# A change to a kernel

A Trainium2 kernel in Tile for eight cores. Each change is traced through the code before it is run; then its result is given, and at the end why.

## The inputs

From the reference program:

~~~python
kernel_name = 'mk_decoder_preln_d1_seqx_r4_d61a82'
~~~

The reference program's inputs, by name, type and shape, before any split over the cores:

~~~text
x: bfloat16 [8, 100, 256]
ctx_768: bfloat16 [8, 361, 192]
L0_attn_a_logit: bfloat16 [256]
L0_attn_W_dx: bfloat16 [272, 256]
L0_attn_b_dx: bfloat16 [256]
L0_attn_W_x: bfloat16 [272, 256]
L0_attn_b_x: bfloat16 [256]
L0_attn_W_gx: bfloat16 [256, 256]
L0_attn_b_gx: bfloat16 [256]
L0_attn_W_ga: bfloat16 [256, 256]
L0_attn_b_ga: bfloat16 [256]
L0_attn_W_o: bfloat16 [256, 256]
L0_attn_b_o: bfloat16 [256]
L0_xattn_Wq: bfloat16 [256, 256]
L0_xattn_bq: bfloat16 [256]
L0_xattn_Wk: bfloat16 [192, 256]
L0_xattn_bk: bfloat16 [256]
L0_xattn_Wv: bfloat16 [192, 256]
L0_xattn_bv: bfloat16 [256]
L0_xattn_Wo: bfloat16 [256, 256]
L0_xattn_bo: bfloat16 [256]
L0_ffn_Wg: bfloat16 [256, 8]
L0_ffn_bg: bfloat16 [8]
L0_ffn_W1: bfloat16 [8, 256, 1024]
L0_ffn_b1: bfloat16 [8, 1024]
L0_ffn_W2: bfloat16 [8, 1024, 256]
L0_ffn_b2: bfloat16 [8, 256]
~~~

## The kernel

This version passes the check below.

~~~python
import numpy as np
import ml_dtypes
import concourse.bass as bass
from concourse import mybir
AF = mybir.ActivationFunctionType
OP = mybir.AluOpType
AX = mybir.AxisListType
BF = mybir.dt.bfloat16
F32 = mybir.dt.float32
U32 = mybir.dt.uint32
T = 100
D = 256
KV = 361
DC = 192
ET = mybir.EngineType
H = 8
E = 8
F = 1024
CAP = 240
GROUPS = [list(range(8))]
def input_shard_spec():
    ax = ("core_a", "core_b", "hbm")
    return {"x": (ax, None, None), "ctx_768": (ax, None, None)}
def _consts():
    c = np.zeros((128, 456), np.float32)
    c[:, 0:128] = np.eye(128)
    for t in range(T):
        c[:t, 128 + t] = 1.0
    pos = np.arange(T)[:, None]
    div = np.exp(np.arange(0, 16, 2) * (-np.log(10000.0) / 16))
    pe = np.zeros((T, 16))
    pe[:, 0::2] = np.sin(pos * div)
    pe[:, 1::2] = np.cos(pos * div)
    c[0:16, 228:328] = pe.T / 100.0
    c[16:18, 228:328] = 1.0
    c[:, 328:456] = 1.0
    return c.astype(ml_dtypes.bfloat16)
def _rank_masks():
    m = np.zeros((8, 8, T), np.float32)
    for p in range(8):
        m[p, :p, :] = 1.0
    return m.astype(ml_dtypes.bfloat16)
def kernel(tc, ins, outs):
    nc = tc.nc
    out = outs[0]
    w = {k.replace("L0_", ""): v for k, v in ins.items()}
    cst_d = nc.inline_tensor(_consts(), name="cst_tab")
    msk_d = nc.inline_tensor(_rank_masks(), name="msk_tab")
    order = tc.manual_schedule(engines={ET.PE, ET.Activation, ET.DVE, ET.SP, ET.Pool})
    with tc.sbuf_pool(name="sb", bufs=1) as sb, tc.psum_pool(name="ps", bufs=1) as pp, order:
        def S(shape, dt=BF, name=None):
            return sb.tile(shape, dt, name=name)
        def P(bank, shape, dt=F32, name=None):
            return pp.tile(shape, dt, name=name, offset=bank * 2048)
        def mm(o, l, r, start, stop, **kw):
            return nc.tensor.matmul(o, l, r, start=start, stop=stop, **kw)
        def col(v):
            return v[:].rearrange("(a p) -> p a", p=128)
        def row(v):
            return v[:].rearrange("(a n) -> a n", a=1)
        zt = S([128, 512], BF, "zt")
        nc.vector.memset(zt[:], 0.0)
        eps = S([T, 1], F32, "eps")
        nc.vector.memset(eps[:], 1e-5)
        half = S([128, 1], F32, "half")
        nc.vector.memset(half[:], 0.5)
        nhalf = S([128, 1], F32, "nhalf")
        nc.vector.memset(nhalf[:], -0.5)
        quart = S([128, 1], F32, "quart")
        nc.vector.memset(quart[:], 0.25)
        x_sb = S([T, D], BF, "x_sb")
        nc.sync.dma_start(out=x_sb[:], in_=w["x"][0])
        cst = S([128, 456], BF, "cst")
        nc.scalar.dma_start(out=cst[:], in_=cst_d[:])
        ident = cst[:, 0:128]
        strict = cst[:T, 128:228]
        pe17 = cst[:17, 228:328]
        pe18 = cst[:18, 228:328]
        ones = cst[:, 328:456]
        def load2(eng, name, rows, cols, p=128):
            t = S([p, rows // p, cols], BF, name + "_sb")
            eng.dma_start(out=t[:], in_=w[name][0:rows, :].rearrange("(a p) c -> p a c", p=p))
            return t
        brow = S([1, 1032], BF, "brow")
        Wx = load2(nc.sync, "attn_W_x", 256, 256)
        al = S([128, 2], BF, "al")
        nc.scalar.dma_start(out=al[:], in_=col(w["attn_a_logit"]))
        Wk = load2(nc.sync, "xattn_Wk", 192, 256, 96)
        nc.scalar.dma_start(out=brow[:, 0:256], in_=row(w["attn_b_gx"]))
        Wq = load2(nc.sync, "xattn_Wq", 256, 256)
        nc.scalar.dma_start(out=brow[:, 256:512], in_=row(w["attn_b_ga"]))
        Wgx = load2(nc.sync, "attn_W_gx", 256, 256)
        Wga = load2(nc.sync, "attn_W_ga", 256, 256)
        ctx = S([128, 3, DC], BF, "ctx")
        nc.sync.dma_start(out=ctx[:, 0:2, :], in_=w["ctx_768"][0, 0:256, :].rearrange("(a p) c -> p a c", p=128))
        nc.sync.dma_start(out=ctx[:105, 2, :], in_=w["ctx_768"][0, 256:361, :])
        Wdx = load2(nc.sync, "attn_W_dx", 256, 256)
        Wo_r = load2(nc.sync, "attn_W_o", 256, 256)
        Wv = load2(nc.sync, "xattn_Wv", 192, 256, 96)
        Wo = load2(nc.sync, "xattn_Wo", 256, 256)
        W1, W2 = [None] * E, [None] * E
        def load_w1(e):
            W1[e] = S([128, 2, F], BF, f"W1_{e}")
            nc.sync.dma_start(out=W1[e][:], in_=w["ffn_W1"][e].rearrange("(a p) f -> p a f", p=128))
        def load_w2(e, parts=1):
            W2[e] = S([128, 8, D], BF, f"W2_{e}")
            n = 8 // parts
            for q in range(parts):
                nc.sync.dma_start(out=W2[e][:, q * n:(q + 1) * n, :],
                                  in_=w["ffn_W2"][e][q * n * 128:(q + 1) * n * 128, :].rearrange("(a p) d -> p a d", p=128))
        load_w1(0)
        Wg = load2(nc.sync, "ffn_Wg", 256, E)
        load_w2(0)
        for e in range(1, E - 2):
            load_w1(e)
            load_w2(e)
        load_w1(E - 2)
        load_w1(E - 1)
        load_w2(E - 2)
        load_w2(E - 1, 2)
        wxa = S([17, 256], BF, "wxa")
        nc.gpsimd.dma_start(out=wxa[0:16, :], in_=w["attn_W_x"][256:272, :])
        nc.gpsimd.dma_start(out=wxa[16:17, :], in_=row(w["attn_b_x"]))
        wd = P(7, [128, 512], F32, "warm_ps")
        def warm(n, cols=512):
            for _ in range(n):
                mm(wd[:, :cols], zt[:, :128], zt[:, :cols], True, True)
        def stats(src, nm):
            st = S([T, 6], F32, nm + "_st")
            nc.vector.bn_stats(st[:], src)
            mv = S([T, 2], F32, nm + "_mv")
            nc.vector.bn_aggr(mv[:], st[:])
            return mv
        def rstd_act(mv, nm):
            lv = S([T, 1], F32, nm + "_lv")
            nc.scalar.activation(lv[:], mv[:, 1:2], AF.Sqrt, bias=eps[:])
            rs = S([T, 1], F32, nm + "_rs")
            nc.vector.reciprocal(rs[:], lv[:])
            return rs
        def apply(src, mv, rs, nm):
            o = S([T, D], BF, nm)
            nc.vector.tensor_scalar(o[:], src, mv[:, 0:1], rs[:], OP.subtract, OP.mult)
            return o
        def transpose2(src, bank, nm):
            tp = P(bank, [128, 2, T], BF, nm + "_tp")
            for j in range(2):
                nc.tensor.transpose(tp[:, j, :], src[:, j * 128:(j + 1) * 128], ident[:T, :T])
            dst = S([128, 2, T], BF, nm + "_T")
            nc.vector.tensor_copy(dst[:], tp[:])
            return dst
        warm(8)
        mv1 = stats(x_sb[:], "ln1")
        rs1 = S([T, 1], F32, "ln1_rs")
        lv1 = S([T, 1], F32, "lv1")
        nc.gpsimd.tensor_scalar(lv1[:], mv1[:, 1:2], 1e-5, None, OP.add)
        nc.gpsimd.tensor_tensor(rs1[:], lv1[:], nhalf[:T, :], OP.pow)
        xn1 = apply(x_sb[:], mv1, rs1, "xn1")
        tha = S([128, 2], F32, "tha")
        nc.scalar.activation(tha[:], al[:], AF.Tanh, scale=0.5)
        aexph = S([128, 2], F32, "aexph")
        nc.gpsimd.tensor_scalar(aexph[:], tha[:], 0.25, 0.25, OP.mult, OP.add)
        sx2 = S([128, 2], F32, "sx2")
        nc.gpsimd.tensor_tensor(sx2[:], aexph[:], aexph[:], OP.mult)
        nc.gpsimd.tensor_scalar(sx2[:], sx2[:], -4.0, 1.0, OP.mult, OP.add)
        sxh = S([128, 2], F32, "sxh")
        nc.gpsimd.tensor_scalar(sx2[:], sx2[:], 0.0, None, OP.max)
        nc.gpsimd.tensor_tensor(sxh[:], sx2[:], half[:].to_broadcast([128, 2]), OP.pow)
        wda = S([18, 256], BF, "wda")
        nc.gpsimd.dma_start(out=wda[0:16, :], in_=w["attn_W_dx"][256:272, :])
        nc.gpsimd.dma_start(out=wda[16:17, :], in_=row(w["attn_b_dx"]))
        nc.gpsimd.dma_start(out=wda[17:18, :], in_=row(w["attn_b_o"]))
        bqT = S([128, 2], BF, "bqT")
        nc.gpsimd.dma_start(out=bqT[:], in_=col(w["xattn_bq"]))
        bvT = S([128, 2], BF, "bvT")
        nc.gpsimd.dma_start(out=bvT[:], in_=col(w["xattn_bv"]))
        nc.gpsimd.dma_start(out=brow[:, 512:768], in_=row(w["xattn_bo"]))
        nc.gpsimd.dma_start(out=brow[:, 768:776], in_=row(w["ffn_bg"]))
        vb1 = S([64, 128], BF, "vb1")
        nc.gpsimd.dma_start(out=vb1[:], in_=w["ffn_b1"][:, :].rearrange("e (a p) -> (e a) p", p=128))
        b2 = S([E, D], BF, "b2")
        nc.gpsimd.dma_start(out=b2[:], in_=w["ffn_b2"][:, :])
        msk = S([8, T], BF, "msk")
        pid = nc.gpsimd.partition_id()
        nc.gpsimd.dma_start(out=msk[:], in_=msk_d[bass.ds(pid, 1), :, :].rearrange("a r t -> (a r) t"))
        identf = S([128, 128], F32, "identf")
        nc.gpsimd.tensor_copy(identf[:], ident)
        wqTp = P(5, [128, 2, 256], BF, "wqTp")
        for a in range(2):
            for b in range(2):
                nc.tensor.transpose(wqTp[:, b, a * 128:(a + 1) * 128], Wq[:, a, b * 128:(b + 1) * 128], ident)
        wkTp = P(6, [128, 2, DC], BF, "wkTp")
        for a in range(2):
            for b in range(2):
                nc.tensor.transpose(wkTp[:, b, a * 96:(a + 1) * 96], Wk[:, a, b * 128:(b + 1) * 128], ident[:96, :96])
        wqT = S([128, 2, 256], BF, "wqT")
        nc.scalar.copy(wqT[:], wqTp[:])
        wkT = S([128, 2, DC], BF, "wkT")
        nc.scalar.copy(wkT[:], wkTp[:])
        xT1 = transpose2(xn1, 1, "x1")
        xhp = P(2, [128, 2, T], F32, "xhp")
        for j in range(2):
            cs = slice(j * 128, (j + 1) * 128)
            mm(xhp[:, j, :], wxa[:, cs], pe17, True, False)
            mm(xhp[:, j, :], Wx[:, 0, cs], xT1[:, 0, :], False, False)
            mm(xhp[:, j, :], Wx[:, 1, cs], xT1[:, 1, :], False, True)
        xh = S([128, 2, T], BF, "xh")
        nc.vector.tensor_tensor(xh[:], xhp[:], sxh[:].unsqueeze(2).to_broadcast([128, 2, T]), OP.mult)
        xh32 = S([128, 2, T], F32, "xh32")
        for j in range(2):
            nc.scalar.mul(xh32[:, j, :], xhp[:, j, :], sxh[:, j:j + 1])
        Ap = P(5, [96, 2, 256], F32, "Ap")
        for a in range(2):
            for j in range(2):
                mm(Ap[:, a, :], wkT[:, j, a * 96:(a + 1) * 96], wqT[:, j, :], j == 0, j == 1)
        sc = float(1.0 / np.sqrt(32.0))
        Ahi = S([96, 2, 256], BF, "Ahi")
        Alo = S([96, 2, 256], BF, "Alo")
        gp = P(3, [128, 4, T], F32, "gp")
        for g, Wt in enumerate((Wgx, Wga)):
            for j in range(2):
                o = gp[:, g * 2 + j, :]
                mm(o, brow[:, g * 256 + j * 128:g * 256 + (j + 1) * 128], ones[0:1, :T], True, False)
                mm(o, Wt[:, 0, j * 128:(j + 1) * 128], xh[:, 0, :], False, False)
                mm(o, Wt[:, 1, j * 128:(j + 1) * 128], xh[:, 1, :], False, True)
        nc.vector.tensor_scalar(Ahi[:], Ap[:], sc, None, OP.mult)
        th = S([128, 4, T], F32, "th")
        nc.scalar.activation(th[:], gp[:], AF.Tanh, scale=0.5)
        ag = S([128, 2, T], F32, "ag")
        nc.vector.scalar_tensor_tensor(ag[:], th[:, 2:4, :], 1.0, aexph[:].unsqueeze(2).to_broadcast([128, 2, T]), OP.add, OP.mult)
        a2 = S([128, 2, T], F32, "a2")
        nc.vector.tensor_tensor(a2[:], ag[:], ag[:], OP.mult)
        om = S([128, 2, T], F32, "om")
        nc.scalar.activation(om[:], a2[:], AF.Sqrt, bias=quart[:], scale=-0.25)
        xg = S([128, 2, T], F32, "xg")
        nc.vector.scalar_tensor_tensor(xg[:], th[:, 0:2, :], 1.0, xh32[:], OP.add, OP.mult)
        rows = [128, 128, 105]
        cTp = P(6, [96, 2, 384], BF, "cTp")
        for a in range(2):
            for t in range(3):
                n = rows[t]
                nc.tensor.transpose(cTp[:, a, t * 128:t * 128 + n], ctx[:n, t, a * 96:(a + 1) * 96], ident[:n, :n])
        cT = S([96, 2, KV], BF, "cT")
        ap_ = P(4, [T, D], F32, "attn_ps")
        mm(ap_[:], pe18, wda[:], True, False)
        mm(ap_[:], xT1[:, 0, :], Wdx[:, 0, :], False, False)
        mm(ap_[:], xT1[:, 1, :], Wdx[:, 1, :], False, False)
        nc.vector.scalar_tensor_tensor(Alo[:], Ap[:], sc, Ahi[:], OP.mult, OP.subtract)
        nc.vector.tensor_tensor(xg[:], om[:], xg[:], OP.mult)
        nc.scalar.copy(cT[:], cTp[:, :, 0:KV])
        hs = S([128, 2, T], BF, "hs")
        for j in range(2):
            nc.vector.tensor_tensor_scan(hs[:, j, :], ag[:, j, :], xg[:, j, :], 0.0, OP.mult, OP.add)
        up = P(6, [96, 2], F32, "up")
        for a in range(2):
            for j in range(2):
                mm(up[:, a:a + 1], wkT[:, j, a * 96:(a + 1) * 96], bqT[:, j:j + 1], j == 0, j == 1)
        u = S([96, 2], BF, "u")
        nc.scalar.mul(u[:], up[:], sc)
        wvTp = P(0, [128, 2, DC], BF, "wvTp")
        for a in range(2):
            for b in range(2):
                nc.tensor.transpose(wvTp[:, b, a * 96:(a + 1) * 96], Wv[:, a, b * 128:(b + 1) * 128], ident[:96, :96])
        wvT = S([128, 2, DC], BF, "wvT")
        nc.scalar.copy(wvT[:], wvTp[:])
        Mhi = S([128, 2, KV], BF, "Mhi")
        Mlo = S([128, 2, KV], BF, "Mlo")
        mps = []
        for j in range(2):
            mp = P(5 + j, [128, KV], F32, f"mp{j}")
            mps.append(mp)
            js = slice(j * 128, (j + 1) * 128)
            mm(mp[:], Ahi[:, 0, js], cT[:, 0, :], True, False)
            mm(mp[:], Ahi[:, 1, js], cT[:, 1, :], False, False)
            mm(mp[:], Alo[:, 0, js], cT[:, 0, :], False, False)
            mm(mp[:], Alo[:, 1, js], cT[:, 1, :], False, True)
            if j == 0:
                mm(ap_[:], hs[:, 0, :], Wo_r[:, 0, :], False, False)
                mm(ap_[:], hs[:, 1, :], Wo_r[:, 1, :], False, True)
        x1 = S([T, D], F32, "x1")
        nc.vector.scalar_tensor_tensor(x1[:], ap_[:], 0.5, x_sb[:], OP.mult, OP.add)
        for j in range(2):
            nc.scalar.copy(Mhi[:, j, :], mps[j][:])
        mv2 = stats(x1[:], "ln2")
        rs2 = rstd_act(mv2, "ln2")
        xn2 = apply(x1[:], mv2, rs2, "xn2")
        Bp = P(0, [96, 2, 256], F32, "Bp")
        for a in range(2):
            for j in range(2):
                mm(Bp[:, a, :], wvT[:, j, a * 96:(a + 1) * 96], Wo[:, j, :], j == 0, j == 1)
        Bm = S([96, 2, 256], BF, "Bm")
        nc.scalar.copy(Bm[:], Bp[:])
        sp = P(2, [T, KV], F32, "sp")
        for a in range(2):
            mm(sp[:], u[:, a:a + 1].to_broadcast([96, T]), cT[:, a, :], a == 0, False)
        xT2 = transpose2(xn2, 1, "x2")
        for j in range(2):
            nc.vector.tensor_tensor(Mlo[:, j, :], mps[j][:], Mhi[:, j, :], OP.subtract)
        for m in (Mhi, Mlo):
            for j in range(2):
                mm(sp[:], xT2[:, j, :], m[:, j, :], False, m is Mlo and j == 1)
        bop = P(4, [T, D], F32, "bop")
        mm(bop[:], ones[0:1, :T], brow[:, 512:768], True, False)
        for j in range(2):
            mm(bop[:], bvT[:, j:j + 1].to_broadcast([128, T]), Wo[:, j, :], False, j == 1)
        VW = S([128, 3, D], BF, "VW")
        vps = [P(5, [128, 2, D], F32, "vp01"), P(6, [128, D], F32, "vp2")]
        for t in range(3):
            n = rows[t]
            o = vps[0][:n, t, :] if t < 2 else vps[1][:n, :]
            for a in range(2):
                mm(o, cT[:, a, t * 128:t * 128 + n], Bm[:, a, :], a == 0, a == 1)
        nmax = S([T, 1], F32, "nmax")
        nc.vector.tensor_reduce(nmax[:], sp[:], AX.X, OP.max, negate=True)
        pr = S([T, KV], BF, "pr")
        ssum = S([T, 1], F32, "ssum")
        nc.scalar.activation(pr[:], sp[:], AF.Exp, bias=nmax[:], accum_out=ssum[:])
        x1b = S([T, D], F32, "x1b")
        nc.vector.tensor_tensor(x1b[:], bop[:], x1[:], OP.add)
        nc.scalar.copy(VW[:, 0:2, :], vps[0][:])
        nc.scalar.copy(VW[:105, 2, :], vps[1][:105, :])
        rsum = S([T, 1], F32, "rsum")
        nc.vector.reciprocal(rsum[:], ssum[:])
        pTp = P(1, [128, 3, T], BF, "pTp")
        pT = S([128, 3, T], BF, "pT")
        for t in range(3):
            n = rows[t]
            nc.tensor.transpose(pTp[:n, t, :], pr[:, t * 128:t * 128 + n], ident[:T, :T])
        nc.vector.tensor_copy(pT[:, 0:2, :], pTp[:, 0:2, :])
        nc.vector.tensor_copy(pT[:105, 2, :], pTp[:105, 2, :])
        b1p = P(0, [128, 64], BF, "b1p")
        nc.tensor.transpose(b1p[:], vb1[:], ident[:64, :64])
        op_ = P(3, [T, D], F32, "xo_ps")
        for t in range(3):
            n = rows[t]
            mm(op_[:], pT[:n, t, :], VW[:n, t, :], t == 0, t == 2)
        rp = P(0, [128, 2, 8], F32, "rp")
        mm(rp[:, 0, :], ones, Wg[:, 0, :], True, False)
        mm(rp[:, 0, :], ones, Wg[:, 1, :], False, True)
        mm(rp[:T, 1, :], ones[0:1, :T], brow[:, 768:776], True, True)
        b1 = S([128, 64], F32, "b1")
        nc.vector.tensor_copy(b1[:], b1p[:])
        x2 = S([T, D], F32, "x2")
        nc.vector.scalar_tensor_tensor(x2[:], op_[:], rsum[:], x1b[:], OP.mult, OP.add)
        mv3 = stats(x2[:], "ln3")
        Wgc = S([128, 2, E], F32, "Wgc")
        nc.vector.scalar_tensor_tensor(Wgc[:], rp[:, 0:1, :].to_broadcast([128, 2, E]), -1.0 / D, Wg[:], OP.mult, OP.add)
        bgb = S([T, E], F32, "bgb")
        nc.vector.tensor_copy(bgb[:], rp[:T, 1, :])
        x2tp = P(2, [128, 2, T], F32, "x2tp")
        for j in range(2):
            nc.tensor.transpose(x2tp[:, j, :], x2[:, j * 128:(j + 1) * 128], identf[:T, :T])
        rs3 = rstd_act(mv3, "ln3")
        x2T = S([128, 2, T], F32, "x2T")
        nc.scalar.copy(x2T[:], x2tp[:])
        xn3 = apply(x2[:], mv3, rs3, "xn3")
        xT3 = transpose2(xn3, 1, "x3")
        lp = P(0, [T, E], F32, "lp")
        for j in range(2):
            mm(lp[:], x2T[:, j, :], Wgc[:, j, :], j == 0, j == 1)
        lg = S([T, E], F32, "lg")
        nc.vector.scalar_tensor_tensor(lg[:], lp[:], rs3[:], bgb[:], OP.mult, OP.add)
        top = S([T, 8], F32, "top")
        nc.vector.max(top[:], lg[:])
        oh = S([T, 2, E], BF, "oh")
        for k in range(2):
            nc.vector.tensor_scalar(oh[:, k, :], lg[:], top[:, k:k + 1], None, OP.is_equal)
        ohf = oh[:].rearrange("t k e -> t (k e)")
        dl = S([T, 1], F32, "dl")
        nc.vector.tensor_tensor(dl[:], top[:, 0:1], top[:, 1:2], OP.subtract)
        hps, hhs = {}, {}
        def w1(e):
            hps[e] = [P(4 + 2 * (e % 2) + b, [128, 4, T], F32, f"hp{e}_{b}") for b in range(2)]
            for f in range(8):
                o = hps[e][f // 4][:, f % 4, :]
                for j in range(2):
                    mm(o, W1[e][:, j, f * 128:(f + 1) * 128], xT3[:, j, :], j == 0, j == 1)
        def gelu(e):
            hh = S([128, 8, T], BF, f"h{e}")
            hhs[e] = hh
            z = S([128, 4, T], F32, f"z{e}")
            nc.vector.tensor_tensor(z[:], hps[e][1][:], b1[:, e * 8 + 4:e * 8 + 8].unsqueeze(2).to_broadcast([128, 4, T]), OP.add)
            for f in range(4):
                nc.scalar.activation(hh[:, f, :], hps[e][0][:, f, :], AF.Gelu_apprx_tanh, bias=b1[:, e * 8 + f:e * 8 + f + 1])
            nc.scalar.activation(hh[:, 4:8, :], z[:], AF.Gelu_apprx_tanh)
        yps = {}
        def w2t(e):
            yps[e] = P(2 + e % 2, [128, 2, T], F32, f"yp{e}")
            for j in range(2):
                for f in range(8):
                    mm(yps[e][:, j, :], W2[e][:, f, j * 128:(j + 1) * 128], hhs[e][:, f, :], f == 0, f == 7)
        w1(0)
        cp = P(0, [1, 16], F32, "cp")
        mm(cp[:], ones[:T, 0:1], ohf, True, True)
        cmine = S([1, 16], BF, "cmine")
        nc.vector.tensor_copy(cmine[:], cp[:])
        gelu(0)
        call = S([8, 16], BF, "call")
        with tc.collective(replica_groups=GROUPS, shared_outs=[call[:]], sems=1) as cc:
            (recv,) = cc.sems
            inc = cc.remote_dma_broadcast_einops(call[:], cmine[:], remote_sem=recv, repeat="R p f -> S (R p) f")
            cc.wait_inc(recv, inc, acquire=[call[:]])
        thg = S([T, 1], F32, "thg")
        nc.scalar.activation(thg[:], dl[:], AF.Tanh, scale=0.5)
        gv = S([T, 2], F32, "gv")
        nc.vector.tensor_scalar(gv[:, 0:1], thg[:], 0.5, 0.5, OP.mult, OP.add)
        nc.vector.tensor_scalar(gv[:, 1:2], thg[:], -0.5, 0.5, OP.mult, OP.add)
        ohg = S([T, 2, E], F32, "ohg")
        nc.vector.tensor_tensor(ohg[:], oh[:], gv[:].unsqueeze(2).to_broadcast([T, 2, E]), OP.mult)
        w1(1)
        gelu(1)
        w2t(0)
        pos = P(0, [T, 2, E], F32, "pos")
        posf = pos[:].rearrange("t k e -> t (k e)")
        mm(posf, strict, ohf, True, False)
        mm(posf, msk[:], call[:], False, False)
        mm(pos[:, 1, :], ones[0:8, :T], call[:, 0:8], False, True)
        gk = S([T, 2, E], F32, "gk")
        nc.vector.scalar_tensor_tensor(gk[:], pos[:], float(CAP) - 0.5, ohg[:], OP.is_lt, OP.mult)
        gs = S([T, E], F32, "gs")
        nc.vector.tensor_tensor(gs[:], gk[:, 0, :], gk[:, 1, :], OP.add)
        gsb = S([T, E], BF, "gsb")
        nc.vector.tensor_copy(gsb[:], gs[:])
        w1(2)
        gbp = [P(b, [128, 4, T], F32, f"gbp{b}") for b in range(2)]
        for e in range(E - 1):
            mm(gbp[e // 4][:, e % 4, :], gsb[:, e:e + 1].to_broadcast([T, 128]), ident[:T, :T], True, True)
        gB = S([128, E, T], F32, "gB")
        nc.vector.tensor_copy(gB[:, 0:4, :], gbp[0][:])
        nc.vector.tensor_copy(gB[:, 4:7, :], gbp[1][:, 0:3, :])
        gelu(2)
        accT = S([128, 2, T], F32, "accT")
        def yacc(e):
            g = gB[:, e:e + 1, :].to_broadcast([128, 2, T])
            if e == 0:
                nc.vector.tensor_tensor(accT[:], yps[e][:], g, OP.mult)
                return
            t = S([128, 2, T], F32, f"yt{e}")
            nc.vector.tensor_tensor(t[:], yps[e][:], g, OP.mult)
            nc.vector.tensor_tensor(accT[:], accT[:], t[:], OP.add)
        yacc(0)
        w2t(1)
        yacc(1)
        gTp = P(0, [E, T], BF, "gTp")
        nc.tensor.transpose(gTp[:], gsb[:], ident[:T, :T])
        gT = S([E, T], BF, "gT")
        nc.vector.tensor_copy(gT[:], gTp[:])
        acc = S([T, D], F32, "acc")
        for e in range(3, E):
            w1(e)
            gelu(e)
            w2t(e - 1)
            if e == 3:
                bp = P(1, [T, D], F32, "bp")
                mm(bp[:], gT[:], b2[:], True, True)
                nc.vector.tensor_tensor(acc[:], bp[:], x2[:], OP.add)
            yacc(e - 1)
        yp7 = P(1, [T, D], F32, "yp7")
        l = E - 1
        for f in range(4):
            mm(yp7[:], hhs[l][:, f, :], W2[l][:, f, :], f == 0, False)
        acp = P(0, [T, 2, 128], F32, "acp")
        for j in range(2):
            nc.tensor.transpose(acp[:, j, :], accT[:, j, :], identf[:])
        for f in range(4, 8):
            mm(yp7[:], hhs[l][:, f, :], W2[l][:, f, :], False, f == 7)
        accb = S([T, D], F32, "accb")
        nc.vector.tensor_tensor(accb[:], acp[:].rearrange("t a c -> t (a c)"), acc[:], OP.add)
        fin = S([T, D], BF, "fin")
        nc.vector.scalar_tensor_tensor(fin[:], yp7[:], gs[:, l:l + 1], accb[:], OP.mult, OP.add)
        every = S([T, 8, D], BF, "every")
        with tc.collective(replica_groups=GROUPS, shared_outs=[every[:]], sems=1) as cc:
            (recv,) = cc.sems
            inc = cc.remote_dma_broadcast_einops(every[:], fin[:], remote_sem=recv, repeat="R p f -> S p R f")
            cc.wait_inc(recv, inc, acquire=[every[:]])
        nc.sync.dma_start(out=out[:, :, :].rearrange("b t d -> t b d"), in_=every[:])
~~~

## The check

Each version is built for the chip and then run in the instruction-level simulator with its race detector on. The run must end, and the outputs must be finite and agree with the reference within bounds. A version can fail by a data race, a semaphore race, a deadlock, NaN or inf, wrong values, a read of memory that it has not written, or a refusal by the build. The simulator fills memory that was never written with NaN and refuses most reads of bytes that still belong to an earlier tile. Tile gives a tile its slot at its first write; tiles of one tag take their slots in the order in which the code first writes them, while other ready work may be reordered; a deadlock over slots is found when the kernel is built.

## Change 1, to the kernel above

~~~diff
--- before.py
+++ after.py
@@ -68,49 +68,56 @@
         nc.vector.memset(nhalf[:], -0.5)
         quart = S([128, 1], F32, "quart")
         nc.vector.memset(quart[:], 0.25)
+        brow = S([128, 776], BF, "brow")
+        nc.vector.memset(brow[:], 0.0)
+        wxa = S([128, 256], BF, "wxa")
+        nc.vector.memset(wxa[:], 0.0)
+        wda = S([128, 256], BF, "wda")
+        nc.vector.memset(wda[:], 0.0)
         x_sb = S([T, D], BF, "x_sb")
         nc.sync.dma_start(out=x_sb[:], in_=w["x"][0])
         cst = S([128, 456], BF, "cst")
         nc.scalar.dma_start(out=cst[:], in_=cst_d[:])
         ident = cst[:, 0:128]
         strict = cst[:T, 128:228]
-        pe17 = cst[:17, 228:328]
-        pe18 = cst[:18, 228:328]
+        pet = cst[:, 228:328]
         ones = cst[:, 328:456]
         def load2(eng, name, rows, cols, p=128):
             t = S([p, rows // p, cols], BF, name + "_sb")
             eng.dma_start(out=t[:], in_=w[name][0:rows, :].rearrange("(a p) c -> p a c", p=p))
             return t
-        brow = S([1, 1032], BF, "brow")
+        W1 = [S([128, 2, F], BF, f"W1_{e}") for e in range(E)]
+        W2 = [S([128, 8, D], BF, f"W2_{e}") for e in range(E)]
+        def load_w1(e):
+            nc.sync.dma_start(out=W1[e][:], in_=w["ffn_W1"][e].rearrange("(a p) f -> p a f", p=128))
+        def load_w2(e, parts=1):
+            n = 8 // parts
+            for q in range(parts):
+                nc.sync.dma_start(out=W2[e][:, q * n:(q + 1) * n, :],
+                                  in_=w["ffn_W2"][e][q * n * 128:(q + 1) * n * 128, :].rearrange("(a p) d -> p a d", p=128))
         Wx = load2(nc.sync, "attn_W_x", 256, 256)
         al = S([128, 2], BF, "al")
         nc.scalar.dma_start(out=al[:], in_=col(w["attn_a_logit"]))
-        Wk = load2(nc.sync, "xattn_Wk", 192, 256, 96)
-        nc.scalar.dma_start(out=brow[:, 0:256], in_=row(w["attn_b_gx"]))
-        Wq = load2(nc.sync, "xattn_Wq", 256, 256)
-        nc.scalar.dma_start(out=brow[:, 256:512], in_=row(w["attn_b_ga"]))
         Wgx = load2(nc.sync, "attn_W_gx", 256, 256)
         Wga = load2(nc.sync, "attn_W_ga", 256, 256)
+        nc.sync.dma_start(out=brow[0:1, 0:256], in_=row(w["attn_b_gx"]))
+        nc.sync.dma_start(out=brow[0:1, 256:512], in_=row(w["attn_b_ga"]))
+        Wk = load2(nc.sync, "xattn_Wk", 192, 256, 96)
+        Wq = load2(nc.sync, "xattn_Wq", 256, 256)
         ctx = S([128, 3, DC], BF, "ctx")
         nc.sync.dma_start(out=ctx[:, 0:2, :], in_=w["ctx_768"][0, 0:256, :].rearrange("(a p) c -> p a c", p=128))
         nc.sync.dma_start(out=ctx[:105, 2, :], in_=w["ctx_768"][0, 256:361, :])
         Wdx = load2(nc.sync, "attn_W_dx", 256, 256)
         Wo_r = load2(nc.sync, "attn_W_o", 256, 256)
+        load_w1(0)
+        vb1 = S([64, 128], BF, "vb1")
+        nc.sync.dma_start(out=vb1[:], in_=w["ffn_b1"][:, :].rearrange("e (a p) -> (e a) p", p=128))
         Wv = load2(nc.sync, "xattn_Wv", 192, 256, 96)
+        Wg = load2(nc.sync, "ffn_Wg", 256, E)
         Wo = load2(nc.sync, "xattn_Wo", 256, 256)
-        W1, W2 = [None] * E, [None] * E
-        def load_w1(e):
-            W1[e] = S([128, 2, F], BF, f"W1_{e}")
-            nc.sync.dma_start(out=W1[e][:], in_=w["ffn_W1"][e].rearrange("(a p) f -> p a f", p=128))
-        def load_w2(e, parts=1):
-            W2[e] = S([128, 8, D], BF, f"W2_{e}")
-            n = 8 // parts
-            for q in range(parts):
-                nc.sync.dma_start(out=W2[e][:, q * n:(q + 1) * n, :],
-                                  in_=w["ffn_W2"][e][q * n * 128:(q + 1) * n * 128, :].rearrange("(a p) d -> p a d", p=128))
-        load_w1(0)
-        Wg = load2(nc.sync, "ffn_Wg", 256, E)
         load_w2(0)
+        b2 = S([E, D], BF, "b2")
+        nc.sync.dma_start(out=b2[:], in_=w["ffn_b2"][:, :])
         for e in range(1, E - 2):
             load_w1(e)
             load_w2(e)
@@ -118,9 +125,10 @@
         load_w1(E - 1)
         load_w2(E - 2)
         load_w2(E - 1, 2)
-        wxa = S([17, 256], BF, "wxa")
         nc.gpsimd.dma_start(out=wxa[0:16, :], in_=w["attn_W_x"][256:272, :])
         nc.gpsimd.dma_start(out=wxa[16:17, :], in_=row(w["attn_b_x"]))
+        nc.gpsimd.dma_start(out=wda[0:16, :], in_=w["attn_W_dx"][256:272, :])
+        nc.gpsimd.dma_start(out=wda[16:17, :], in_=row(w["attn_b_dx"]))
         wd = P(7, [128, 512], F32, "warm_ps")
         def warm(n, cols=512):
             for _ in range(n):
@@ -154,36 +162,35 @@
         lv1 = S([T, 1], F32, "lv1")
         nc.gpsimd.tensor_scalar(lv1[:], mv1[:, 1:2], 1e-5, None, OP.add)
         nc.gpsimd.tensor_tensor(rs1[:], lv1[:], nhalf[:T, :], OP.pow)
-        xn1 = apply(x_sb[:], mv1, rs1, "xn1")
         tha = S([128, 2], F32, "tha")
         nc.scalar.activation(tha[:], al[:], AF.Tanh, scale=0.5)
         aexph = S([128, 2], F32, "aexph")
-        nc.gpsimd.tensor_scalar(aexph[:], tha[:], 0.25, 0.25, OP.mult, OP.add)
+        nc.vector.tensor_scalar(aexph[:], tha[:], 0.25, 0.25, OP.mult, OP.add)
         sx2 = S([128, 2], F32, "sx2")
-        nc.gpsimd.tensor_tensor(sx2[:], aexph[:], aexph[:], OP.mult)
-        nc.gpsimd.tensor_scalar(sx2[:], sx2[:], -4.0, 1.0, OP.mult, OP.add)
+        nc.vector.scalar_tensor_tensor(sx2[:], aexph[:], -4.0, aexph[:], OP.mult, OP.mult)
+        nc.vector.tensor_scalar(sx2[:], sx2[:], 1.0, 0.0, OP.add, OP.max)
         sxh = S([128, 2], F32, "sxh")
-        nc.gpsimd.tensor_scalar(sx2[:], sx2[:], 0.0, None, OP.max)
         nc.gpsimd.tensor_tensor(sxh[:], sx2[:], half[:].to_broadcast([128, 2]), OP.pow)
-        wda = S([18, 256], BF, "wda")
-        nc.gpsimd.dma_start(out=wda[0:16, :], in_=w["attn_W_dx"][256:272, :])
-        nc.gpsimd.dma_start(out=wda[16:17, :], in_=row(w["attn_b_dx"]))
+        xn1 = apply(x_sb[:], mv1, rs1, "xn1")
         nc.gpsimd.dma_start(out=wda[17:18, :], in_=row(w["attn_b_o"]))
         bqT = S([128, 2], BF, "bqT")
         nc.gpsimd.dma_start(out=bqT[:], in_=col(w["xattn_bq"]))
         bvT = S([128, 2], BF, "bvT")
         nc.gpsimd.dma_start(out=bvT[:], in_=col(w["xattn_bv"]))
-        nc.gpsimd.dma_start(out=brow[:, 512:768], in_=row(w["xattn_bo"]))
-        nc.gpsimd.dma_start(out=brow[:, 768:776], in_=row(w["ffn_bg"]))
-        vb1 = S([64, 128], BF, "vb1")
-        nc.gpsimd.dma_start(out=vb1[:], in_=w["ffn_b1"][:, :].rearrange("e (a p) -> (e a) p", p=128))
-        b2 = S([E, D], BF, "b2")
-        nc.gpsimd.dma_start(out=b2[:], in_=w["ffn_b2"][:, :])
+        nc.gpsimd.dma_start(out=brow[0:1, 512:768], in_=row(w["xattn_bo"]))
+        nc.gpsimd.dma_start(out=brow[0:1, 768:776], in_=row(w["ffn_bg"]))
         msk = S([8, T], BF, "msk")
         pid = nc.gpsimd.partition_id()
         nc.gpsimd.dma_start(out=msk[:], in_=msk_d[bass.ds(pid, 1), :, :].rearrange("a r t -> (a r) t"))
         identf = S([128, 128], F32, "identf")
         nc.gpsimd.tensor_copy(identf[:], ident)
+        xT1 = transpose2(xn1, 1, "x1")
+        xhp = P(2, [128, 2, T], F32, "xhp")
+        for j in range(2):
+            cs = slice(j * 128, (j + 1) * 128)
+            mm(xhp[:, j, :], wxa[:, cs], pet, True, False)
+            mm(xhp[:, j, :], Wx[:, 0, cs], xT1[:, 0, :], False, False)
+            mm(xhp[:, j, :], Wx[:, 1, cs], xT1[:, 1, :], False, True)
         wqTp = P(5, [128, 2, 256], BF, "wqTp")
         for a in range(2):
             for b in range(2):
@@ -196,18 +203,18 @@
         nc.scalar.copy(wqT[:], wqTp[:])
         wkT = S([128, 2, DC], BF, "wkT")
         nc.scalar.copy(wkT[:], wkTp[:])
-        xT1 = transpose2(xn1, 1, "x1")
-        xhp = P(2, [128, 2, T], F32, "xhp")
-        for j in range(2):
-            cs = slice(j * 128, (j + 1) * 128)
-            mm(xhp[:, j, :], wxa[:, cs], pe17, True, False)
-            mm(xhp[:, j, :], Wx[:, 0, cs], xT1[:, 0, :], False, False)
-            mm(xhp[:, j, :], Wx[:, 1, cs], xT1[:, 1, :], False, True)
         xh = S([128, 2, T], BF, "xh")
         nc.vector.tensor_tensor(xh[:], xhp[:], sxh[:].unsqueeze(2).to_broadcast([128, 2, T]), OP.mult)
         xh32 = S([128, 2, T], F32, "xh32")
         for j in range(2):
             nc.scalar.mul(xh32[:, j, :], xhp[:, j, :], sxh[:, j:j + 1])
+        gp = P(3, [128, 4, T], F32, "gp")
+        for g, Wt in enumerate((Wgx, Wga)):
+            for j in range(2):
+                o = gp[:, g * 2 + j, :]
+                mm(o, brow[:, g * 256 + j * 128:g * 256 + (j + 1) * 128], ones[:, :T], True, False)
+                mm(o, Wt[:, 0, j * 128:(j + 1) * 128], xh[:, 0, :], False, False)
+                mm(o, Wt[:, 1, j * 128:(j + 1) * 128], xh[:, 1, :], False, True)
         Ap = P(5, [96, 2, 256], F32, "Ap")
         for a in range(2):
             for j in range(2):
@@ -215,14 +222,8 @@
         sc = float(1.0 / np.sqrt(32.0))
         Ahi = S([96, 2, 256], BF, "Ahi")
         Alo = S([96, 2, 256], BF, "Alo")
-        gp = P(3, [128, 4, T], F32, "gp")
-        for g, Wt in enumerate((Wgx, Wga)):
-            for j in range(2):
-                o = gp[:, g * 2 + j, :]
-                mm(o, brow[:, g * 256 + j * 128:g * 256 + (j + 1) * 128], ones[0:1, :T], True, False)
-                mm(o, Wt[:, 0, j * 128:(j + 1) * 128], xh[:, 0, :], False, False)
-                mm(o, Wt[:, 1, j * 128:(j + 1) * 128], xh[:, 1, :], False, True)
-        nc.vector.tensor_scalar(Ahi[:], Ap[:], sc, None, OP.mult)
+        nc.gpsimd.tensor_scalar(Ahi[:], Ap[:], sc, None, OP.mult)
+        nc.gpsimd.scalar_tensor_tensor(Alo[:], Ap[:], sc, Ahi[:], OP.mult, OP.subtract)
         th = S([128, 4, T], F32, "th")
         nc.scalar.activation(th[:], gp[:], AF.Tanh, scale=0.5)
         ag = S([128, 2, T], F32, "ag")
@@ -241,10 +242,9 @@
                 nc.tensor.transpose(cTp[:, a, t * 128:t * 128 + n], ctx[:n, t, a * 96:(a + 1) * 96], ident[:n, :n])
         cT = S([96, 2, KV], BF, "cT")
         ap_ = P(4, [T, D], F32, "attn_ps")
-        mm(ap_[:], pe18, wda[:], True, False)
+        mm(ap_[:], pet, wda[:], True, False)
         mm(ap_[:], xT1[:, 0, :], Wdx[:, 0, :], False, False)
         mm(ap_[:], xT1[:, 1, :], Wdx[:, 1, :], False, False)
-        nc.vector.scalar_tensor_tensor(Alo[:], Ap[:], sc, Ahi[:], OP.mult, OP.subtract)
         nc.vector.tensor_tensor(xg[:], om[:], xg[:], OP.mult)
         nc.scalar.copy(cT[:], cTp[:, :, 0:KV])
         hs = S([128, 2, T], BF, "hs")
@@ -294,12 +294,12 @@
             mm(sp[:], u[:, a:a + 1].to_broadcast([96, T]), cT[:, a, :], a == 0, False)
         xT2 = transpose2(xn2, 1, "x2")
         for j in range(2):
-            nc.vector.tensor_tensor(Mlo[:, j, :], mps[j][:], Mhi[:, j, :], OP.subtract)
+            nc.gpsimd.tensor_tensor(Mlo[:, j, :], mps[j][:], Mhi[:, j, :], OP.subtract)
         for m in (Mhi, Mlo):
             for j in range(2):
                 mm(sp[:], xT2[:, j, :], m[:, j, :], False, m is Mlo and j == 1)
         bop = P(4, [T, D], F32, "bop")
-        mm(bop[:], ones[0:1, :T], brow[:, 512:768], True, False)
+        mm(bop[:], ones[:, :T], brow[:, 512:768], True, False)
         for j in range(2):
             mm(bop[:], bvT[:, j:j + 1].to_broadcast([128, T]), Wo[:, j, :], False, j == 1)
         VW = S([128, 3, D], BF, "VW")
@@ -336,7 +336,7 @@
         rp = P(0, [128, 2, 8], F32, "rp")
         mm(rp[:, 0, :], ones, Wg[:, 0, :], True, False)
         mm(rp[:, 0, :], ones, Wg[:, 1, :], False, True)
-        mm(rp[:T, 1, :], ones[0:1, :T], brow[:, 768:776], True, True)
+        mm(rp[:T, 1, :], ones[:, :T], brow[:, 768:776], True, True)
         b1 = S([128, 64], F32, "b1")
         nc.vector.tensor_copy(b1[:], b1p[:])
         x2 = S([T, D], F32, "x2")
~~~

### Trace

1. The hunks, in order.
- Setup: `brow` becomes [128, 776], `wxa` and `wda` become [128, 256]; all three are zeroed by DVE memsets. `pe17`/`pe18` become `pet = cst[:, 228:328]`.
- Loads: the `W1`/`W2` tiles are created in lists up front. `brow` 0:512 moves from the ACT queue to SP as row 0. `vb1` and `b2` move from the Pool queue to SP. `Wk`, `Wq` and `Wg` are reordered.
- `wxa` loses its late allocation, and the `wda` rows 0:17 load earlier on Pool.
- `aexph` and `sx2` move from Pool to DVE, and `xn1` is applied later.
- `xT1`/`xhp` (banks 1, 2) are issued before `wqTp`/`wkTp` (banks 5, 6); `gp` (bank 3) before `Ap` (bank 5).
- `Ahi`, `Alo` and later `Mlo` move from DVE to `nc.gpsimd`; their inputs are `Ap` (bank 5) and `mps` (banks 5, 6).
- The `bop` and `rp` bias matmuls use 128 rows of `ones` and `brow`.

2. The widened bias rows. `mm(o, brow[:, ...], ones[:, :T], True, False)` now contracts over 128 partitions. Could rows 1 to 127 add anything? `nc.vector.memset(brow[:], 0.0)` writes all 776 columns on all partitions, and every later DMA names `brow[0:1, ...]`. `c[:, 328:456] = 1.0` makes all rows of `ones` one, so the sum is row 0 times 1 plus 127 zeros. Columns 0:256, 256:512, 512:768 and 768:776 fill 776 exactly; the old columns 776:1032 had no reader. The values are unchanged.

3. The position operand. `pet` has 128 rows: 0:16 hold the encoding, 16:18 are ones, and the rest stay zero from `np.zeros`. For `wxa`, rows 0:16 and 16:17 are loaded and row 17 stays at the memset's zero, so the extra one in `pet` row 17 contributes nothing. For `wda`, row 17 receives `attn_b_o` through `wda[17:18, :]`, as before. Rows 18 to 127 are 0 times 0. Stationary and moving operands agree at K=128. The `ap_` result is [T, 256] in bank 4, 1024 bytes.

4. Memset against DMA on the same bytes: is the write order held? Each is one Tile tile, written first by DVE and then by a DMA on SP or Pool; Tile tracks that write-after-write and gives the DMA a wait on the memset. The two early `wda` DMAs and the later row 17 DMA touch disjoint partitions, and the `ap_` matmul reads the whole tile and so depends on all of them. No unordered pair remains here.

5. Weight tiles. `W1 = [S(...) for e in range(E)]` names each tile `W1_0` to `W1_7`, so the names, and hence the tags, stay distinct. The calls `load_w1(0)`, 1 to 5, 6 and 7 cover all eight, as do the `load_w2` calls; `load_w2(E - 1, 2)` writes chunks 0:4 and 4:8. Space: the weight tiles keep 16 x 4096 bytes; `brow` falls from 2064 to 1552 bytes per partition; `wxa` and `wda` keep 512 bytes each, because a narrow tile already reserved its bytes on all partitions. No growth follows.

6. Moved loads. `vb1` is written on SP before the transpose into `b1p`, `b2` before `mm(bp[:], gT[:], b2[:], ...)`, `Wg` before `rp`. Each reader names the same tile, so the dependency follows it across queues.

7. The gate scalars. Old: `aexph*aexph`, then times -4 plus 1, then max with 0. New: `(aexph * -4) * aexph`, then plus 1, then max 0. For aexph = 0.5 both give 0; for 0.25 both give 0.75. The `pow` stays on Pool and reads `sx2` and `half`, both in SBUF. The values hold.

8. Is there a wait cycle under the manual order? DVE: stats, `aexph` (waits for the ACT `tha`, which waits for the `al` DMA), `sx2`, then `xn1` (waits for the Pool `rs1`, which needs only `mv1` and `nhalf`). Pool: `lv1`, `rs1`, then `sxh`, which waits for `sx2`, already earlier on DVE. PE: `xT1` transposes, `xhp`, `wqTp`, `wkTp`, then `gp`, which waits for `xh` on DVE, then `Ap`, which waits for the ACT copies. ACT: `wqT`, `wkT`, `xh32`. Every arrow points to an earlier entry, so none closes a cycle.

9. The reordered banks. `Ap` reuses bank 5 after `wqTp` has been copied by ACT, and `mp0` reuses bank 5 after the last reader of `Ap`, now the Pool `Alo` instruction. As an ordering matter the tile release covers that reader whichever engine it runs on.

10. Operand legality of the moved arithmetic. The line is `nc.gpsimd.tensor_scalar(Ahi[:], Ap[:], sc, None, OP.mult)`. Where does `Ap` live? `Ap = P(5, [96, 2, 256], F32, "Ap")`, and `P` allocates from `pp`, which is `tc.psum_pool(name="ps", bufs=1)`. The input is therefore PSUM bank 5, 2048 bytes on 96 partitions, and the engine is explicitly Pool rather than `nc.any`, so nothing routes it elsewhere. The Trainium skill's PSUM page states that GpSimd has no PSUM read or write port, and that any GpSimd operation with a PSUM operand fails the compiler back end's verifier with "GPSIMD Instructions cannot access PSUM". This suspicion does not close.

11. The neighbours share it. `nc.gpsimd.scalar_tensor_tensor(Alo[:], Ap[:], sc, Ahi[:], ...)` reads the same bank. `nc.gpsimd.tensor_tensor(Mlo[:, j, :], mps[j][:], Mhi[:, j, :], OP.subtract)` reads `mps[0]` in bank 5 for j=0 and `mps[1]` in bank 6 for j=1. That makes four Pool instructions with a PSUM input, all in straight-line code. The other Pool compute, `lv1`, `rs1`, `sxh` and `identf`, has only SBUF operands.

12. Remaining hunks. `bop` and `rp` have K=128 on both sides; `rp[:T, 1, :]` writes 100 partitions by 8 columns. `rp` uses start=True again in bank 0 after the first group has finished, and `b1p` in that bank is a separate tile whose ordering is unchanged. Nothing further turns up.

13. Weighing. The zero-padding, load moves, DVE gate arithmetic and PE reordering hold by the lines above. The Pool reads of `Ap` and `mps` are illegal on every schedule and do not depend on timing or data. Such an operand is a static property, found when the kernel is built, ahead of any run. The forecast is that the build refuses the kernel at the `Ahi` instruction.

Verdict before the run: the build refuses it (chance of passing: 3 in 100).

### Result

The version was refused by the build.

~~~text
ValueError: I-282 (InstTensorScalarPtr): ins[0], tensor 'Ap_275', is in PSUM, which the Pool engine (nc.gpsimd) cannot read or write, and the compiler refuses it. Issue this instruction on nc.vector or nc.scalar, or give it a tensor in SBUF
~~~

## Trying a fix

Steps 10 and 11 found this fault. The message's `Ap_275` at `ins[0]` of I-282 is the PSUM tile of bank 5 that the Pool `Ahi` line reads; `Alo` and both `Mlo` instructions share the slip. A repair must issue all three lines on an engine that reaches PSUM, here `nc.vector`.

~~~diff
--- before.py
+++ after.py
@@ -223,6 +223,6 @@
         Ahi = S([96, 2, 256], BF, "Ahi")
         Alo = S([96, 2, 256], BF, "Alo")
-        nc.gpsimd.tensor_scalar(Ahi[:], Ap[:], sc, None, OP.mult)
-        nc.gpsimd.scalar_tensor_tensor(Alo[:], Ap[:], sc, Ahi[:], OP.mult, OP.subtract)
+        nc.vector.tensor_scalar(Ahi[:], Ap[:], sc, None, OP.mult)
+        nc.vector.scalar_tensor_tensor(Alo[:], Ap[:], sc, Ahi[:], OP.mult, OP.subtract)
         th = S([128, 4, T], F32, "th")
         nc.scalar.activation(th[:], gp[:], AF.Tanh, scale=0.5)
@@ -295,5 +295,5 @@
         xT2 = transpose2(xn2, 1, "x2")
         for j in range(2):
-            nc.gpsimd.tensor_tensor(Mlo[:, j, :], mps[j][:], Mhi[:, j, :], OP.subtract)
+            nc.vector.tensor_tensor(Mlo[:, j, :], mps[j][:], Mhi[:, j, :], OP.subtract)
         for m in (Mhi, Mlo):
             for j in range(2):
~~~

No Pool instruction then names a PSUM tile, and each moved one has a single PSUM input. `Alo` now precedes `ag` on DVE and waits for `Ap`; `Ap` stands behind `gp`, whose `xh` is earlier on DVE, so no cycle forms. Bank 5 passes to `mp0` after `Alo` as before, and space is unchanged. A fault hidden behind the refusal, in the zeroed operands or moved loads, is the remaining small risk. Chance of passing: 93 in 100.

The patched version passed the check.

The pass confirms that no illegal Pool operand remains and that the new order on DVE has no wait cycle; the patched version was not run on a chip. The patch cures the fault and adds no wait beyond those of the operands and of the DVE queue, in which `ag` now stands behind `Alo`. It gives up the change's move of `Ahi`, `Alo` and `Mlo` off DVE. The earlier place of `Alo`, before `ag`, stays. No hunk was tested alone. For the `Ahi` line, the word "must" before the patch is too strong: the message also allows that instruction, I-282, to stay on Pool if it is given a tensor in SBUF, for example a copy of `Ap` made by `nc.vector` or `nc.scalar`.

## Why change 1 failed

The rule that decides the case is that Pool can neither read nor write PSUM; the refusal states it, and the Trainium skill's PSUM page agrees. It is a property of engine and operand, so no order of instructions or wait can satisfy it. Before the change these lines stood on `nc.vector`, which may read PSUM, with one PSUM tensor input each.

On a chip. The build refuses this version, so no program exists and nothing reaches a chip.

The trace in hindsight. The decisive step is 10, which sets the pool that allocated `Ap` against the explicit engine. Step 11 holds too: its four instructions are `Ahi`, `Alo` and two of `Mlo`, and all four are on `nc.vector` in the patched version. The space figures of step 5, 1552 bytes against 2064 for `brow` and 512 each for `wxa` and `wda`, recount correctly. The patched version keeps the zero-padded rows, the moved loads and the reordered matmuls, so its pass settles those doubts, together, for the check.

To carry over. When a change moves arithmetic to `nc.gpsimd`, trace every operand to the pool that allocated it; a tile from the PSUM pool makes the build refuse the instruction.
